# A change to a kernel

A Trainium2 kernel in Tile for eight cores. Each change is traced through the code before it is run; then its result is given, and at the end why.

## The inputs

From the reference program:

~~~python
kernel_name = 'mk_xattn_ffn_d2_seqx_r4_0787e5'
~~~

The reference program's inputs, by name, type and shape, before any split over the cores:

~~~text
x: bfloat16 [2, 1024, 256]
ctx_1024: bfloat16 [2, 77, 256]
L0_xattn_Wq: bfloat16 [256, 16, 64]
L0_xattn_Wk: bfloat16 [256, 16, 64]
L0_xattn_Wv: bfloat16 [256, 16, 64]
L0_xattn_scale_q: bfloat16 [64]
L0_xattn_scale_k: bfloat16 [64]
L0_xattn_Wo: bfloat16 [16, 64, 256]
L0_xattn_bo: bfloat16 [256]
L0_ffn_router_w: bfloat16 [256, 8]
L0_ffn_w_in: bfloat16 [8, 256, 256]
L0_ffn_b_in: bfloat16 [8, 256]
L0_ffn_w_out: bfloat16 [8, 256, 256]
L0_ffn_b_out: bfloat16 [8, 256]
L1_xattn_W: bfloat16 [256, 512]
L1_xattn_b: bfloat16 [256]
L1_ffn_router_w: bfloat16 [8, 256]
L1_ffn_router_b: bfloat16 [8]
L1_ffn_w1: bfloat16 [8, 1024, 256]
L1_ffn_b1: bfloat16 [8, 1024]
L1_ffn_w2: bfloat16 [8, 256, 1024]
L1_ffn_b2: bfloat16 [8, 256]
~~~

## The kernel

This version passes the check below.

~~~python
import concourse.bass as bass
import concourse.tile as tile
from concourse import mybir
BF = mybir.dt.bfloat16
F32 = mybir.dt.float32
ALU = mybir.AluOpType
ACT = mybir.ActivationFunctionType
AX = mybir.AxisListType
P = 128
NT = 2
TOK = 256
D = 256
NH = 16
DH = 64
NK = 77
E = 8
EPS_LN = 1e-5
EPS_RMS = 1e-6
GROUPS = [list(range(8))]
def input_shard_spec():
    all8 = ("core_a", "core_b", "hbm")
    return {
        "x": ("core_a", ("core_b", "hbm"), None),
        "ctx_1024": ("core_a", None, None),
        "L1_ffn_w1": (all8, None, None),
        "L1_ffn_w2": (all8, None, None),
    }
class Need:
    def __init__(self, *keys, **res):
        self.keys, self.res = keys, res
class Cost:
    def __init__(self, pe=0.0, act=0.0, dve=0.0, pool=0.0, lat=0.0, key=None, rel=None):
        self.pe, self.act, self.dve, self.pool, self.lat = pe, act, dve, pool, lat
        self.key, self.rel = key, rel or {}
class Sched:
    def __init__(self, res):
        self.streams, self.done = [], {}
        self.res = {k: [0.0] * n for k, n in res.items()}
        self.clk = dict(pe=0.0, act=0.0, dve=0.0, pool=0.0)
    def add(self, prio, gen, ready=0.0):
        self.streams.append([prio, len(self.streams), ready, gen, next(gen)])
    def ready(self, s):
        t = s[2]
        for k in s[4].keys:
            if k not in self.done:
                return None
            t = max(t, self.done[k])
        for r, n in s[4].res.items():
            free = sorted(self.res[r])
            if len(free) < n:
                return None
            t = max(t, free[n - 1])
        return t
    def run(self):
        while self.streams:
            cand = []
            for s in self.streams:
                r = self.ready(s)
                if r is not None:
                    cand.append((max(r, self.clk["pe"]), s[0], s[1], s))
            assert cand, "no stream can go on"
            now, _, _, s = min(cand, key=lambda c: c[:3])
            for r, n in s[4].res.items():
                self.res[r] = sorted(self.res[r])[n:]
            if now > self.clk["pe"] + 0.4:
                self.awake(now - self.clk["pe"] - 0.3)
            c = next(s[3])
            t = now
            if c.pe:
                t = self.clk["pe"] = now + c.pe
                t += 0.1
            for e in ("act", "dve", "pool"):
                w = getattr(c, e)
                if w:
                    t = self.clk[e] = max(t, self.clk[e]) + w
                    t += 0.06
            t += c.lat
            for r, n in c.rel.items():
                self.res[r] += [t] * n
            if c.key is not None:
                self.done[c.key] = t
            s[2] = t
            try:
                s[4] = next(s[3])
            except StopIteration:
                self.streams.remove(s)
def kernel(tc, ins, outs):
    nc = tc.nc
    from contextlib import ExitStack
    with ExitStack() as ctx:
        const = ctx.enter_context(tc.tile_pool(name="const", bufs=1))
        work = ctx.enter_context(tc.tile_pool(name="work", bufs=2))
        small = ctx.enter_context(tc.tile_pool(name="small", bufs=4))
        hpool = ctx.enter_context(tc.tile_pool(name="hpool", bufs=4))
        psum = ctx.enter_context(
            tc.tile_pool(name="psum", bufs=7, space=bass.MemoryType.PSUM)
        )
        idle = ctx.enter_context(
            tc.tile_pool(name="idle", bufs=1, space=bass.MemoryType.PSUM)
        )
        def ps(shape, dt=F32):
            return psum.tile(shape, dt, tag="ps", name="ps")
        nc.scalar.preload_act_table_set("natural_log_exp_and_others")
        ident = const.tile([P, P], BF, name="ident")
        nc.gpsimd.memset(ident[:], 1.0)
        nc.gpsimd.affine_select(
            out=ident[:], in_=ident[:], compare_op=ALU.is_equal, fill=0.0, base=0,
            pattern=[[-1, P]], channel_multiplier=1,
        )
        negh = const.tile([P, 1], F32, name="negh")
        nc.vector.memset(negh[:], -0.5)
        epsr = const.tile([P, 1], F32, name="epsr")
        nc.vector.memset(epsr[:], EPS_RMS)
        etile = const.tile([P, E], F32, name="etile")
        nc.vector.memset(etile[:], 2.718281828459045)
        ones64 = const.tile([P, P], BF, name="ones64")
        nc.vector.memset(ones64[:], 0.0)
        nc.vector.memset(ones64[0:64, 0:64], 1.0)
        nc.vector.memset(ones64[64:128, 64:128], 1.0)
        inv128 = const.tile([P, P], BF, name="inv128")
        nc.vector.memset(inv128[:], 1.0 / 128)
        onesc = const.tile([P, 1], BF, name="onesc")
        nc.vector.memset(onesc[:], 1.0)
        kTb = const.tile([P, 8, 2, NK], BF, name="kTb")
        nc.vector.memset(kTb[:], 0.0)
        v1 = const.tile([NK, NH, DH + 1], BF, name="v1")
        nc.vector.memset(v1[:, :, DH:DH + 1], 1.0)
        def load_w(name, eng, view, shape):
            t = const.tile(shape, BF, name=name)
            eng.dma_start(out=t[:], in_=view)
            return t
        def qkv_view(name):
            return ins[name][:, :, :].rearrange("(p k) h e -> p k (h e)", k=2)
        wi_v = ins["L0_ffn_w_in"][:, :, :].rearrange("e (p k) h -> p e k h", k=2)
        wo_v = ins["L0_ffn_w_out"][:, :, :].rearrange("e (p m) d -> p e m d", m=2)
        xs = load_w("xs", nc.sync, ins["x"][0, :, :].rearrange("(t p) d -> p t d", p=P), [P, NT, D])
        cs = load_w("cs", nc.scalar, ins["ctx_1024"][0, :, :], [NK, D])
        wk = load_w("wk", nc.sync, qkv_view("L0_xattn_Wk"), [P, 2, 1024])
        wq = load_w("wq", nc.scalar, qkv_view("L0_xattn_Wq"), [P, 2, 1024])
        sqk = const.tile([P, 2], BF, name="sqk")
        for i, nm in enumerate(("L0_xattn_scale_q", "L0_xattn_scale_k")):
            for hh in range(2):
                nc.sync.dma_start(
                    out=sqk[hh * 64:(hh + 1) * 64, i:i + 1],
                    in_=ins[nm][:].unsqueeze(1),
                )
        w1n = load_w(
            "w1n", nc.sync,
            ins["L1_ffn_w1"][0, :, :].rearrange("(p j) d -> p j d", j=8), [P, 8, D],
        )
        wv = load_w("wv", nc.scalar, qkv_view("L0_xattn_Wv"), [P, 2, 1024])
        w2n = load_w(
            "w2n", nc.sync,
            ins["L1_ffn_w2"][0, :, :].rearrange("(q p) h -> p q h", p=P), [P, 2, 1024],
        )
        wo = load_w(
            "wo", nc.sync,
            ins["L0_xattn_Wo"][:, :, :].rearrange("h e d -> (h e) d").rearrange("(c p) d -> p c d", p=P),
            [P, 8, D],
        )
        lw = load_w(
            "lw", nc.sync, ins["L1_xattn_W"][:, :].rearrange("(q p) d -> p q d", p=P), [P, 2, 512]
        )
        win, wout = [], []
        for q in range(2):
            win.append(load_w(f"win{q}", nc.sync, wi_v[:, 4 * q:4 * q + 4], [P, 4, 2, D]))
            wout.append(load_w(f"wout{q}", nc.sync, wo_v[:, 4 * q:4 * q + 4], [P, 4, 2, D]))
        sel = const.tile([P, 8, NK], BF, name="sel")
        nc.vector.tensor_scalar(
            out=sel[:], in0=ident[:, 0:8].unsqueeze(2).to_broadcast([P, 8, NK]),
            scalar1=-1.0, scalar2=None, op0=ALU.mult,
        )
        xnT = const.tile([P, 2, TOK], BF, name="xnT")
        cT = const.tile([P, 2, NK], BF, name="cT")
        qnT = const.tile([P, 8, TOK], BF, name="qnT")
        mts = [[const.tile([P, P], BF, name=f"mt{t}{h}") for h in range(2)] for t in range(NT)]
        for t in range(NT):
            for h in range(2):
                nc.gpsimd.memset(mts[t][h][:], 0.0)
        mT = [const.tile([P, TOK], BF, name=f"mT{h}") for h in range(2)]
        PT = const.tile([NK, 8, 2, TOK], BF, name="PT")
        x1 = const.tile([P, NT, D], F32, name="x1")
        x1T = [const.tile([P, 2, P], BF, name=f"x1T{t}") for t in range(NT)]
        x2 = const.tile([P, NT, D], F32, name="x2")
        x3 = const.tile([P, NT, D], F32, name="x3")
        x3T = const.tile([P, 2, TOK], BF, name="x3T")
        x4 = const.tile([P, NT, D], F32, name="x4")
        yb = [const.tile([P, D], BF, name=f"yb{t}") for t in range(NT)]
        binT = const.tile([P, 2, E], F32, name="binT")
        b1T = const.tile([P, 8, E], F32, name="b1T")
        rw1 = const.tile([P, 2, E], BF, name="rw1")
        lwT = const.tile([P, 4, D], BF, name="lwT")
        mb = const.tile([P, 2, P], BF, name="mb")
        sc = const.tile([P, 1], F32, name="sc")
        wsrc = [const.tile([P, 8, P], BF, name=f"wsrc{i}") for i in range(4)]
        wall = [const.tile([P, 8, 1024], BF, name=f"wall{i}") for i in range(4)]
        S = Sched(dict(ps=7, h0=4, h1=3, h2=3))
        wake = const.tile([P, 2 * P], BF, name="wake")
        nc.vector.memset(wake[:], 0.0)
        wps = idle.tile([P, 2 * P], F32, name="wps")
        def awake(us):
            for _ in range(int(us / 0.14)):
                nc.tensor.matmul(wps[:], lhsT=wake[:, 0:P], rhs=wake[:], start=True, stop=True)
        S.awake = awake
        for k, t in dict(
            x=3.2, ctx=3.4, wk=5.5, wq=7.1, sqk=7.5, w1n=9.0, wv=10.5, w2n=12.0, wo=13.5,
            lw=16.0, win0=18.0, win1=21.0, p0=28.0, p1=34.0, p2=40.0, p3=46.0,
        ).items():
            S.done[k] = t
        def layernorm(xin):
            yield Need()
            st = small.tile([P, 6], F32, name="st")
            nc.vector.bn_stats(out=st[:], in_=xin)
            mv = small.tile([P, 2], F32, name="mv")
            nc.vector.bn_aggr(out=mv[:], in_=st[:])
            ve = small.tile([P, 1], F32, name="ve")
            nc.vector.tensor_scalar_add(out=ve[:], in0=mv[:, 1:2], scalar1=EPS_LN)
            rs = small.tile([P, 1], F32, name="rs")
            nc.gpsimd.tensor_tensor(out=rs[:], in0=ve[:], in1=negh[:], op=ALU.pow)
            yield Cost(dve=0.85, pool=0.6)
            yield Need()
            xn = work.tile([P, D], BF, name="xn", bufs=3)
            nc.vector.tensor_scalar(
                out=xn[:], in0=xin, scalar1=mv[:, 0:1], scalar2=rs[:],
                op0=ALU.subtract, op1=ALU.mult,
            )
            yield Cost(dve=0.3)
            return xn
        def transpose_x(xn, dst, strided, key, rel=0):
            yield Need(ps=1)
            pt = ps([P, 2, P], BF)
            for k in range(2):
                src = xn[:].rearrange("p (a k) -> p k a", k=2)[:, k] if strided else xn[:, k * P:(k + 1) * P]
                nc.tensor.transpose(pt[:, k, :], src, ident[:])
            nc.vector.tensor_copy(out=dst, in_=pt[:])
            yield Cost(pe=0.12, dve=0.2, rel=dict(ps=1 + rel), key=key)
        small_in = {}
        def s_load():
            yield Need("xnT0", "xnT1")
            bob = load_w("bob", nc.gpsimd, ins["L0_xattn_bo"][:].partition_broadcast(P), [P, D])
            rw0 = load_w(
                "rw0", nc.gpsimd,
                ins["L0_ffn_router_w"][:, :].rearrange("(p k) e -> p k e", k=2), [P, 2, E],
            )
            binr = load_w("binr", nc.gpsimd, ins["L0_ffn_b_in"][:, :], [E, D])
            bout = load_w("bout", nc.gpsimd, ins["L0_ffn_b_out"][:, :], [E, D])
            rw1r = load_w("rw1r", nc.gpsimd, ins["L1_ffn_router_w"][:, :], [E, D])
            b1r = load_w("b1r", nc.gpsimd, ins["L1_ffn_b1"][:, :], [E, 1024])
            b2r = load_w("b2r", nc.gpsimd, ins["L1_ffn_b2"][:, :], [E, D])
            lbb = load_w("lbb", nc.gpsimd, ins["L1_xattn_b"][:].partition_broadcast(P), [P, D])
            rb1 = load_w("rb1", nc.gpsimd, ins["L1_ffn_router_b"][:].partition_broadcast(P), [P, E])
            small_in.update(bob=bob, rw0=rw0, binr=binr, bout=bout, rw1r=rw1r, b1r=b1r, b2r=b2r, lbb=lbb, rb1=rb1)
            yield Cost(pool=9.0, key="smalls")
        def s_x(t):
            yield Need("x")
            yield Cost()
            xn = yield from layernorm(xs[:, t, :])
            yield from transpose_x(xn, xnT[:, :, t * P:(t + 1) * P], True, f"xnT{t}")
        def s_c():
            yield Need("ctx", ps=1)
            pt = ps([P, 2, 80], BF)
            for k in range(2):
                nc.tensor.transpose(
                    pt[:, k, 0:NK], cs[:].rearrange("n (a k) -> n k a", k=2)[:, k], ident[0:NK, 0:NK]
                )
            nc.vector.tensor_copy(out=cT[:], in_=pt[:, :, 0:NK])
            yield Cost(pe=0.12, dve=0.15, rel=dict(ps=1), key="cT")
            yield Need("smalls", ps=1)
            mp = ps([P, 2])
            for k in range(2):
                nc.tensor.matmul(
                    mp[:, k:k + 1], lhsT=cs[:, k * P:(k + 1) * P], rhs=onesc[0:NK, :], start=True, stop=True
                )
            nc.vector.tensor_scalar(
                out=mb[:], in0=mp[:].unsqueeze(2).to_broadcast([P, 2, P]), scalar1=1.0 / NK, scalar2=None,
                op0=ALU.mult,
            )
            yield Cost(pe=0.1, dve=0.4, rel=dict(ps=1), key="mb")
        def s_sc():
            yield Need("sqk")
            nc.vector.scalar_tensor_tensor(
                out=sc[:], in0=sqk[:, 0:1], scalar=0.125, in1=sqk[:, 1:2], op0=ALU.mult, op1=ALU.mult
            )
            yield Cost(dve=0.1, key="sc")
        def inv_rms(src, shape):
            n = shape[1] * shape[2]
            sq = work.tile(shape, BF, name="sq")
            nc.scalar.activation(out=sq[:], in_=src, func=ACT.Square)
            return sq
        def inv_rms2(sq, shape):
            sp = ps(shape)
            nc.tensor.matmul(sp[:], lhsT=ones64[:], rhs=sq[:], start=True, stop=True)
            ln = work.tile(shape, F32, name="ln")
            nc.scalar.activation(out=ln[:], in_=sp[:], func=ACT.Ln, scale=1.0 / DH, bias=epsr[:])
            rr = work.tile(shape, F32, name="rr")
            nc.scalar.activation(out=rr[:], in_=ln[:], func=ACT.Exp, scale=-0.5)
            return rr
        def s_q(b):
            yield Need("xnT0", "xnT1", "wq", ps=2)
            qp = ps([P, 2, TOK])
            for i in range(2):
                c = 2 * b + i
                for k in range(2):
                    nc.tensor.matmul(
                        qp[:, i, :], lhsT=wq[:, k, c * P:(c + 1) * P], rhs=xnT[:, k, :],
                        start=(k == 0), stop=(k == 1),
                    )
            sq = inv_rms(qp[:], [P, 2, TOK])
            yield Cost(pe=0.43, act=0.5)
            yield Need()
            rr = inv_rms2(sq, [P, 2, TOK])
            nc.vector.tensor_tensor(out=qnT[:, 2 * b:2 * b + 2], in0=qp[:], in1=rr[:], op=ALU.mult)
            yield Cost(pe=0.21, act=1.05, dve=0.6, rel=dict(ps=2), key=f"q{b}")
        def s_k(b):
            yield Need("cT", "wk", ps=2)
            kp = ps([P, 4, NK])
            for i in range(4):
                c = 4 * b + i
                for k in range(2):
                    nc.tensor.matmul(
                        kp[:, i, :], lhsT=wk[:, k, c * P:(c + 1) * P], rhs=cT[:, k, :],
                        start=(k == 0), stop=(k == 1),
                    )
            sq = inv_rms(kp[:], [P, 4, NK])
            yield Cost(pe=0.35, act=0.4)
            yield Need("sc")
            rr = inv_rms2(sq, [P, 4, NK])
            for hh in range(2):
                pr = slice(hh * 64, hh * 64 + 64)
                nc.vector.scalar_tensor_tensor(
                    out=kTb[pr, 4 * b:4 * b + 4, hh, :], in0=kp[pr], scalar=sc[pr], in1=rr[pr],
                    op0=ALU.mult, op1=ALU.mult,
                )
            yield Cost(pe=0.13, act=0.8, dve=0.8, rel=dict(ps=2), key=f"k{b}")
        def s_v(b):
            yield Need("cT", "wv", ps=1)
            vp = ps([NK, 512])
            for k in range(2):
                nc.tensor.matmul(
                    vp[:], lhsT=cT[:, k, :], rhs=wv[:, k, b * 512:(b + 1) * 512],
                    start=(k == 0), stop=(k == 1),
                )
            nc.scalar.copy(
                out=v1[:, 8 * b:8 * b + 8, 0:DH], in_=vp[:].rearrange("n (h e) -> n h e", e=DH)
            )
            yield Cost(pe=0.43, act=0.5, rel=dict(ps=1), key=f"v{b}")
        def s_max(t, b):
            yield Need(f"q{b}", f"k{b // 2}", ps=1)
            sp = ps([P, 2, 2, NK])
            for i in range(2):
                c = 2 * b + i
                nc.tensor.matmul(
                    sp[:, i], lhsT=qnT[:, c, t * P:(t + 1) * P], rhs=kTb[:, c], start=True, stop=True,
                )
            nc.vector.reduce_max(
                out=mts[t][b // 2][:, 4 * (b % 2):4 * (b % 2) + 4],
                in_=sp[:].rearrange("p i j n -> p (i j) n"), axis=AX.X,
            )
            yield Cost(pe=0.14, dve=0.42, rel=dict(ps=1), key=f"m{t}{b}")
        def s_mT(t, h):
            yield Need(f"m{t}{2 * h}", f"m{t}{2 * h + 1}", ps=1)
            pt = ps([P, P], BF)
            nc.tensor.transpose(pt[:], mts[t][h][:], ident[:])
            nc.vector.tensor_copy(out=mT[h][:, t * P:(t + 1) * P], in_=pt[:])
            yield Cost(pe=0.06, dve=0.15, rel=dict(ps=1), key=f"mT{t}{h}")
        def s_p(c):
            h = c // 4
            yield Need(f"mT0{h}", f"mT1{h}", ps=1)
            sp = ps([NK, 2, TOK])
            for j in range(2):
                nc.tensor.matmul(sp[:, j, :], lhsT=kTb[:, c, j, :], rhs=qnT[:, c, :], start=True, stop=False)
                nc.tensor.matmul(
                    sp[:, j, :], lhsT=sel[:, 2 * (c % 4) + j, :], rhs=mT[h][:], start=False, stop=True
                )
            nc.scalar.activation(out=PT[:, c], in_=sp[:], func=ACT.Exp)
            if c == 7:
                dummy = small.tile([1, 1], F32, name="dummy")
                nc.scalar.activation(out=dummy[:], in_=PT[0:1, 7, 1, 0:1], func=ACT.Gelu_apprx_tanh)
            yield Cost(pe=0.43, act=0.5 if c < 7 else 2.0, rel=dict(ps=1), key=f"P{c}")
        def s_o(t):
            on = work.tile([P, NH, DH], BF, name="on")
            for hl in (range(0, 6), range(6, 12), range(12, 16)):
                n = len(hl)
                yield Need(*[f"P{c}" for c in range(hl[0] // 2, hl[-1] // 2 + 1)], "v0", "v1", ps=1)
                op = ps([P, n, DH + 1])
                for i, h in enumerate(hl):
                    nc.tensor.matmul(
                        op[:, i, :], lhsT=PT[:, h // 2, h % 2, t * P:(t + 1) * P], rhs=v1[:, h, :],
                        start=True, stop=True,
                    )
                rz = small.tile([P, 6], F32, name="rz")
                nc.vector.reciprocal(out=rz[:, 0:n], in_=op[:, :, DH])
                nc.vector.tensor_tensor(
                    out=on[:, hl[0]:hl[0] + n, :], in0=op[:, :, 0:DH],
                    in1=rz[:, 0:n].unsqueeze(2).to_broadcast([P, n, DH]), op=ALU.mult,
                )
                yield Cost(pe=0.04 * n, dve=0.2 + 0.07 * n, rel=dict(ps=1), lat=-0.6)
            oT = work.tile([P, 8, P], BF, name="oT")
            onf = on[:].rearrange("p h e -> p (h e)")
            for g in range(2):
                yield Need(ps=1)
                pt = ps([P, 4, P], BF)
                for c in range(4):
                    nc.tensor.transpose(pt[:, c, :], onf[:, (4 * g + c) * P:(4 * g + c + 1) * P], ident[:])
                if g == 0:
                    nc.vector.tensor_copy(out=oT[:, 0:4], in_=pt[:])
                    yield Cost(pe=0.22, dve=0.35, rel=dict(ps=1), lat=-0.3)
                else:
                    nc.scalar.copy(out=oT[:, 4:8], in_=pt[:])
                    yield Cost(pe=0.22, act=0.5, rel=dict(ps=1))
            yield Need("wo", "smalls", ps=1)
            ap_ = ps([P, D])
            nc.tensor.matmul(ap_[:], lhsT=ident[:], rhs=xs[:, t, :], start=True, stop=False)
            nc.tensor.matmul(ap_[:], lhsT=inv128[:], rhs=small_in["bob"][:], start=False, stop=False)
            for c in range(8):
                nc.tensor.matmul(ap_[:], lhsT=oT[:, c, :], rhs=wo[:, c, :], start=False, stop=(c == 7))
            nc.scalar.copy(out=x1[:, t, :], in_=ap_[:])
            yield Cost(pe=1.07, lat=0.05)
            xn = yield from layernorm(ap_[:])
            yield from transpose_x(xn, x1T[t][:], True, f"x1T{t}", rel=1)
        def s_route(t, xkey, xT, rw, rbias, name, brow, addto):
            yield Need(xkey, "smalls", "bT", ps=1)
            rw, brow = small_in.get(rw, rw1), small_in[brow]
            rbias = small_in.get(rbias)
            lp = ps([P, E])
            for k in range(2):
                nc.tensor.matmul(lp[:], lhsT=xT[:, k, :], rhs=rw[:, k, :], start=(k == 0), stop=(k == 1))
            lg = small.tile([P, E], F32, name="lg")
            if rbias is None:
                nc.vector.tensor_copy(out=lg[:], in_=lp[:])
            else:
                nc.vector.tensor_tensor(out=lg[:], in0=lp[:], in1=rbias[:], op=ALU.add)
            mx = small.tile([P, 8], F32, name="mx")
            nc.vector.max(out=mx[:], in_=lg[:])
            df = small.tile([P, E], F32, name="df")
            nc.vector.tensor_scalar(out=df[:], in0=lg[:], scalar1=mx[:, 0:1], scalar2=None, op0=ALU.subtract)
            pe = small.tile([P, E], F32, name="pe")
            nc.gpsimd.tensor_tensor(out=pe[:], in0=etile[:], in1=df[:], op=ALU.pow)
            yield Cost(pe=0.06, dve=0.5, pool=1.65, lat=0.1, rel=dict(ps=1))
            yield Need()
            sm = small.tile([P, 1], F32, name="sm")
            nc.vector.reduce_sum(out=sm[:], in_=pe[:], axis=AX.X)
            gm = small.tile([P, E], F32, name="gm")
            nc.vector.scalar_tensor_tensor(
                out=gm[:], in0=lg[:], scalar=mx[:, 1:2], in1=pe[:], op0=ALU.is_ge, op1=ALU.mult
            )
            rs = small.tile([P, 1], F32, name="rsm")
            nc.vector.reciprocal(out=rs[:], in_=sm[:])
            gate = small.tile([P, E], F32, name="gate")
            nc.vector.tensor_scalar(out=gate[:], in0=gm[:], scalar1=rs[:], scalar2=None, op0=ALU.mult)
            gates[name] = gate
            gb = small.tile([P, E], BF, name="gb")
            nc.vector.tensor_copy(out=gb[:], in_=gate[:])
            yield Cost(dve=0.6, key=name)
            yield Need(ps=1)
            pt = ps([E, P], BF)
            nc.tensor.transpose(pt[:], gb[:], ident[:])
            gT = small.tile([E, P], BF, name="gT")
            nc.vector.tensor_copy(out=gT[:], in_=pt[:])
            yield Cost(pe=0.06, dve=0.15, rel=dict(ps=1))
            yield Need(ps=1)
            bp = ps([P, D])
            nc.tensor.matmul(bp[:], lhsT=gT[:], rhs=brow[:], start=True, stop=True)
            key = addto(t, bp[:], None)
            yield Cost(pe=0.11, dve=0.4, rel=dict(ps=1), key=key)
        gates = {}
        count = {}
        def adder(name, base, acc, total, final):
            def add(t, src, scalar):
                n = count[name, t] = count.get((name, t), 0) + 1
                out = acc[:, t, :] if n < total or final is None else final[t][:]
                in1 = (base if n == 1 else acc)[:, t, :]
                if scalar is None:
                    nc.vector.tensor_tensor(out=out, in0=src, in1=in1, op=ALU.add)
                else:
                    nc.vector.scalar_tensor_tensor(
                        out=out, in0=src, scalar=scalar, in1=in1, op0=ALU.mult, op1=ALU.add
                    )
                return f"{name}{t}" if n == total else None
            return add
        add0 = adder("x2", x1, x2, 9, None)
        add1 = adder("y", x3, x4, 17, yb)
        def s_f0(t, e):
            yield Need(f"x1T{t}", "bT", f"win{e // 4}", ps=1, h0=1)
            wi = win[e // 4][:, e % 4]
            hp = ps([P, 2, P])
            for m in range(2):
                for k in range(2):
                    nc.tensor.matmul(
                        hp[:, m, :], lhsT=wi[:, k].rearrange("p (a m) -> p m a", m=2)[:, m],
                        rhs=x1T[t][:, k, :], start=(k == 0), stop=(k == 1),
                    )
            hT = hpool.tile([P, 2, P], BF, name="hT0")
            for m in range(2):
                nc.scalar.activation(
                    out=hT[:, m, :], in_=hp[:, m, :], func=ACT.Gelu_apprx_tanh, bias=binT[:, m, e:e + 1]
                )
            yield Cost(pe=0.22, act=0.51, rel=dict(ps=1))
            yield Need(f"g0{t}", ps=1)
            yp = ps([P, D])
            for m in range(2):
                nc.tensor.matmul(
                    yp[:], lhsT=hT[:, m, :], rhs=wout[e // 4][:, e % 4, m, :],
                    start=(m == 0), stop=(m == 1),
                )
            key = add0(t, yp[:], gates[f"g0{t}"][:, e:e + 1])
            yield Cost(pe=0.22, dve=0.4, rel=dict(ps=1, h0=1), key=key)
        def s_l1(t):
            yield Need("lwT", "mb", f"x2{t}", ps=2)
            lp = ps([P, D])
            for k in range(2):
                nc.tensor.matmul(lp[:], lhsT=mb[:, k, :], rhs=lwT[:, 2 + k, :], start=(k == 0), stop=False)
            nc.tensor.matmul(lp[:], lhsT=inv128[:], rhs=small_in["lbb"][:], start=False, stop=False)
            yield Cost(pe=0.33, lat=-0.4)
            xn = yield from layernorm(x2[:, t, :])
            x2T = work.tile([P, 2, P], BF, name="x2T")
            yield Need()
            pt = ps([P, 2, P], BF)
            for k in range(2):
                nc.tensor.transpose(pt[:, k, :], xn[:, k * P:(k + 1) * P], ident[:])
            nc.vector.tensor_copy(out=x2T[:], in_=pt[:])
            yield Cost(pe=0.12, dve=0.2, rel=dict(ps=1))
            yield Need()
            for k in range(2):
                nc.tensor.matmul(lp[:], lhsT=x2T[:, k, :], rhs=lwT[:, k, :], start=False, stop=(k == 1))
            nc.vector.tensor_tensor(out=x3[:, t, :], in0=lp[:], in1=x2[:, t, :], op=ALU.add)
            yield Cost(pe=0.22, dve=0.4, rel=dict(ps=1))
            xn = yield from layernorm(x3[:, t, :])
            yield from transpose_x(xn, x3T[:, :, t * P:(t + 1) * P], False, f"x3T{t}")
        def s_f1(half, e, ts):
            n = len(ts) * P
            tag = f"h{len(ts)}"
            tok = slice(ts[0] * P, ts[0] * P + n)
            per = 512 // n
            w1v = wall[2 * half][:, e].rearrange("p (k i h) -> p k i h", k=2, i=4)
            w2v_ = wall[2 * half + 1][:, e].rearrange("p (i d) -> p i d", i=4)
            yield Need(*[f"x3T{t}" for t in ts], f"p{2 * half}", "bT", ps=4 // per, **{tag: 1})
            hT = hpool.tile([P, 4, n], BF, name="hT1", tag=tag, bufs=3)
            for g in range(4 // per):
                hp = ps([P, per, n])
                for i in range(per):
                    j = g * per + i
                    for k in range(2):
                        nc.tensor.matmul(
                            hp[:, i, :], lhsT=w1v[:, k, j, :], rhs=x3T[:, k, tok],
                            start=(k == 0), stop=(k == 1),
                        )
                for i in range(per):
                    j = g * per + i
                    nc.scalar.activation(
                        out=hT[:, j, :], in_=hp[:, i, :], func=ACT.Gelu_apprx_tanh,
                        bias=b1T[:, 4 * half + j, e:e + 1],
                    )
            yield Cost(
                pe=8 * 0.0004167 * n, act=4 * (0.358 if n == 256 else 0.251),
                lat=-0.4 if n == 256 else 0, rel=dict(ps=4 // per),
            )
            for ti, t in enumerate(ts):
                yield Need(f"g1{t}", f"p{2 * half + 1}", ps=1)
                yp = ps([P, D])
                for j in range(4):
                    nc.tensor.matmul(
                        yp[:], lhsT=hT[:, j, ti * P:(ti + 1) * P], rhs=w2v_[:, j, :],
                        start=(j == 0), stop=(j == 3),
                    )
                key = add1(t, yp[:], gates[f"g1{t}"][:, e:e + 1])
                rel = dict(ps=1)
                lat = -0.56
                if ti == len(ts) - 1:
                    rel[tag] = 1
                    lat = 0
                yield Cost(pe=0.43, dve=0.4, lat=lat, rel=rel, key=key)
        def s_w1(half):
            yield Need("w1n", ps=1)
            pt = ps([P, 2, 4, P], BF)
            for k in range(2):
                for i in range(4):
                    nc.tensor.transpose(pt[:, k, i, :], w1n[:, 4 * half + i, k * P:(k + 1) * P], ident[:])
            nc.vector.tensor_copy(out=wsrc[2 * half][:], in_=pt[:].rearrange("p k i h -> p (k i) h"))
            yield Cost(pe=0.44, dve=0.6, rel=dict(ps=1), key=f"ws{2 * half}")
        def s_w2(half):
            w2v = w2n[:].rearrange("p q (a j) -> p q j a", j=8)
            yield Need("w2n", ps=1)
            pt = ps([P, 4, 2, P], BF)
            for i in range(4):
                for q in range(2):
                    nc.tensor.transpose(pt[:, i, q, :], w2v[:, q, 4 * half + i], ident[:])
            nc.vector.tensor_copy(out=wsrc[2 * half + 1][:], in_=pt[:].rearrange("p i q h -> p (i q) h"))
            yield Cost(pe=0.44, dve=0.6, rel=dict(ps=1), key=f"ws{2 * half + 1}")
        def s_bc():
            yield Need("ws0", "ws1", "ws2", "ws3")
            with tc.collective(
                replica_groups=GROUPS, shared_outs=[w[:] for w in wall], sems=4
            ) as cc:
                incs = []
                for i in range(4):
                    incs.append(cc.remote_dma_broadcast_einops(
                        wall[i][:], wsrc[i][:].rearrange("p a b -> p (a b)"),
                        remote_sem=cc.sems[i], repeat="R p f -> S p R f",
                    ))
                for i in range(4):
                    cc.wait_inc(cc.sems[i], incs[i], acquire=[wall[i][:]])
            yield Cost()
        def s_small():
            yield Need("smalls", ps=1)
            pt = ps([P, 12, E], BF)
            for m in range(2):
                nc.tensor.transpose(
                    pt[:, m, :], small_in["binr"][:].rearrange("e (a m) -> e m a", m=2)[:, m], ident[0:E, 0:E]
                )
            for j in range(8):
                nc.tensor.transpose(
                    pt[:, 2 + j, :], small_in["b1r"][:].rearrange("e (a j) -> e j a", j=8)[:, j], ident[0:E, 0:E]
                )
            for k in range(2):
                nc.tensor.transpose(pt[:, 10 + k, :], small_in["rw1r"][:, k * P:(k + 1) * P], ident[0:E, 0:E])
            nc.vector.tensor_copy(out=binT[:], in_=pt[:, 0:2])
            nc.vector.tensor_copy(out=b1T[:], in_=pt[:, 2:10])
            nc.vector.tensor_copy(out=rw1[:], in_=pt[:, 10:12])
            yield Cost(pe=0.4, dve=0.4, rel=dict(ps=1), key="bT")
        def s_lw():
            yield Need("lw", ps=1)
            pt = ps([P, 4, 2, P], BF)
            for kk in range(4):
                for q in range(2):
                    nc.tensor.transpose(pt[:, kk, q, :], lw[:, q, kk * P:(kk + 1) * P], ident[:])
            nc.vector.tensor_copy(out=lwT[:], in_=pt[:].rearrange("p a q e -> p a (q e)"))
            yield Cost(pe=0.44, dve=0.6, rel=dict(ps=1), key="lwT")
        for t in range(NT):
            S.add(0, s_x(t))
        S.add(1, s_c())
        S.add(1, s_sc())
        S.add(0.5, s_load())
        for b in range(2):
            S.add(2, s_k(b))
        for b in range(4):
            S.add(3 + b * 0.1, s_q(b))
            for t in range(NT):
                S.add(4 + b * 0.1, s_max(t, b))
        for h in range(2):
            for t in range(NT):
                S.add(2.5, s_mT(t, h))
        for c in range(8):
            S.add(5 + 0.1 * c, s_p(c))
        for b in range(2):
            S.add(4.5, s_v(b))
        for half in range(2):
            S.add(2.2, s_w1(half))
            S.add(2.2, s_w2(half))
        S.add(2.2, s_bc())
        S.add(7, s_small())
        S.add(7.5, s_lw())
        for t in range(NT):
            S.add(6 + 0.5 * t, s_o(t))
            S.add(10 + t, s_route(t, f"x1T{t}", x1T[t], "rw0", None, f"g0{t}", "bout", add0))
            for e in range(E):
                S.add(20 + 10 * t + e, s_f0(t, e))
            S.add(12 + t, s_l1(t))
            S.add(14 + t, s_route(t, f"x3T{t}", x3T[:, :, t * P:(t + 1) * P], "rw1", "rb1", f"g1{t}", "b2r", add1))
        units = (
            [(0, e, [0]) for e in range(6)]
            + [(0, e, [0, 1]) for e in range(6, 8)]
            + [(0, e, [1]) for e in range(4)]
            + [(1, e, [0, 1]) for e in range(8)]
            + [(0, e, [1]) for e in range(4, 6)]
        )
        for i, u in enumerate(units):
            S.add(50 + i, s_f1(*u))
        ET = mybir.EngineType
        with tc.manual_schedule(engines={ET.PE, ET.Activation, ET.DVE, ET.Pool}):
            S.run()
        ov = outs[0][:, :, :].rearrange("b s d -> (b s) d").rearrange("(r t p) d -> t p r d", t=NT, p=P)
        ev = [const.tile([P, 8, D], BF, name=f"ev{t}", tag=("wq", "wk")[t]) for t in range(NT)]
        with tc.collective(
            replica_groups=GROUPS, shared_outs=[e_[:] for e_ in ev], sems=2
        ) as cc:
            incs = []
            for t in range(NT):
                incs.append(cc.remote_dma_broadcast_einops(
                    ev[t][:], yb[t][:], remote_sem=cc.sems[t], repeat="R p f -> S p R f"
                ))
            for t in range(NT):
                cc.wait_inc(cc.sems[t], incs[t], acquire=[ev[t][:]])
        for t in range(NT):
            nc.sync.dma_start(out=ov[t], in_=ev[t][:])
~~~

## The check

Each version is built for the chip and then run in the instruction-level simulator with its race detector on. The run must end, and the outputs must be finite and agree with the reference within bounds. A version can fail by a data race, a semaphore race, a deadlock, NaN or inf, wrong values, a read of memory that it has not written, or a refusal by the build. The simulator fills memory that was never written with NaN and refuses most reads of bytes that still belong to an earlier tile. Tile gives a tile its slot at its first write; tiles of one tag take their slots in the order in which the code first writes them, while other ready work may be reordered; a deadlock over slots is found when the kernel is built.

## Change 1, to the kernel above

~~~diff
--- before.py
+++ after.py
@@ -64,6 +64,7 @@
                 self.res[r] = sorted(self.res[r])[n:]
             if now > self.clk["pe"] + 0.4:
                 self.awake(now - self.clk["pe"] - 0.3)
+                self.clk["pe"] = now - 0.3
             c = next(s[3])
             t = now
             if c.pe:
@@ -101,6 +102,8 @@
         def ps(shape, dt=F32):
             return psum.tile(shape, dt, tag="ps", name="ps")
         nc.scalar.preload_act_table_set("natural_log_exp_and_others")
+        wake = const.tile([P, 2 * P], BF, name="wake")
+        nc.vector.memset(wake[:], 0.0)
         ident = const.tile([P, P], BF, name="ident")
         nc.gpsimd.memset(ident[:], 1.0)
         nc.gpsimd.affine_select(
@@ -194,17 +197,15 @@
         sc = const.tile([P, 1], F32, name="sc")
         wsrc = [const.tile([P, 8, P], BF, name=f"wsrc{i}") for i in range(4)]
         wall = [const.tile([P, 8, 1024], BF, name=f"wall{i}") for i in range(4)]
-        S = Sched(dict(ps=7, h0=4, h1=3, h2=3))
-        wake = const.tile([P, 2 * P], BF, name="wake")
-        nc.vector.memset(wake[:], 0.0)
+        S = Sched(dict(ps=7, rms=3, h0=4, h1=3, h2=3))
         wps = idle.tile([P, 2 * P], F32, name="wps")
         def awake(us):
-            for _ in range(int(us / 0.14)):
+            for _ in range(int(us / 0.22)):
                 nc.tensor.matmul(wps[:], lhsT=wake[:, 0:P], rhs=wake[:], start=True, stop=True)
         S.awake = awake
         for k, t in dict(
-            x=3.2, ctx=3.4, wk=5.5, wq=7.1, sqk=7.5, w1n=9.0, wv=10.5, w2n=12.0, wo=13.5,
-            lw=16.0, win0=18.0, win1=21.0, p0=28.0, p1=34.0, p2=40.0, p3=46.0,
+            x=2.3, ctx=2.5, wk=4.3, wq=5.9, sqk=7.6, wv=7.5, w1n=9.1, w2n=10.7, wo=12.6,
+            lw=13.4, win0=17.0, win1=20.0, p0=26.0, p1=32.0, p2=38.0, p3=44.0,
         ).items():
             S.done[k] = t
         def layernorm(xin):
@@ -284,19 +285,19 @@
             yield Cost(dve=0.1, key="sc")
         def inv_rms(src, shape):
             n = shape[1] * shape[2]
-            sq = work.tile(shape, BF, name="sq")
+            sq = work.tile(shape, BF, name="sq", bufs=3)
             nc.scalar.activation(out=sq[:], in_=src, func=ACT.Square)
             return sq
         def inv_rms2(sq, shape):
             sp = ps(shape)
             nc.tensor.matmul(sp[:], lhsT=ones64[:], rhs=sq[:], start=True, stop=True)
-            ln = work.tile(shape, F32, name="ln")
+            ln = work.tile(shape, F32, name="ln", bufs=3)
             nc.scalar.activation(out=ln[:], in_=sp[:], func=ACT.Ln, scale=1.0 / DH, bias=epsr[:])
-            rr = work.tile(shape, F32, name="rr")
+            rr = work.tile(shape, F32, name="rr", bufs=3)
             nc.scalar.activation(out=rr[:], in_=ln[:], func=ACT.Exp, scale=-0.5)
             return rr
         def s_q(b):
-            yield Need("xnT0", "xnT1", "wq", ps=2)
+            yield Need("xnT0", "xnT1", "wq", ps=2, rms=1)
             qp = ps([P, 2, TOK])
             for i in range(2):
                 c = 2 * b + i
@@ -310,9 +311,9 @@
             yield Need()
             rr = inv_rms2(sq, [P, 2, TOK])
             nc.vector.tensor_tensor(out=qnT[:, 2 * b:2 * b + 2], in0=qp[:], in1=rr[:], op=ALU.mult)
-            yield Cost(pe=0.21, act=1.05, dve=0.6, rel=dict(ps=2), key=f"q{b}")
+            yield Cost(pe=0.21, act=1.05, dve=0.6, rel=dict(ps=2, rms=1), key=f"q{b}")
         def s_k(b):
-            yield Need("cT", "wk", ps=2)
+            yield Need("cT", "wk", ps=2, rms=1)
             kp = ps([P, 4, NK])
             for i in range(4):
                 c = 4 * b + i
@@ -331,7 +332,7 @@
                     out=kTb[pr, 4 * b:4 * b + 4, hh, :], in0=kp[pr], scalar=sc[pr], in1=rr[pr],
                     op0=ALU.mult, op1=ALU.mult,
                 )
-            yield Cost(pe=0.13, act=0.8, dve=0.8, rel=dict(ps=2), key=f"k{b}")
+            yield Cost(pe=0.13, act=0.8, dve=0.8, rel=dict(ps=2, rms=1), key=f"k{b}")
         def s_v(b):
             yield Need("cT", "wv", ps=1)
             vp = ps([NK, 512])
~~~

### Trace

1. The diff, in order.
 - `Sched.run` gains `self.clk["pe"] = now - 0.3` after `self.awake(...)`. It touches only the Python clock.
 - `wake` and its memset move up to just after the table preload. It is the same `[P, 2 * P]` BF tile in `const`.
 - `Sched` gains `rms=3`; `awake` divides by 0.22 instead of 0.14; the estimates for `x`, `ctx`, `wk` and others change.
 - Tags `sq`, `ln` and `rr` go from 2 to 3 slots.
 - `s_q` and `s_k` take `rms=1` in their first `Need` and give it back with `rel=dict(ps=2, rms=1)`.

2. The clock. Can it run backwards or spoil the choice of streams? The branch runs only if `now > clk + 0.4`, so `now - 0.3` exceeds the old clock by more than 0.1. With old clock 0 and `now = 2.3`, `awake(2.0)` issues int(2.0/0.22) = 9 matmuls and the clock becomes 2.0. If the step has `pe=0`, as `s_x`'s bare `Cost()` does, the clock stays at 2.0. The old code left it at 0 and filled the same gap again. The clock only grows, and only emission order and the number of filler matmuls depend on it.

3. The filler matmuls. They write `wps`, `[P, 2 * P]` F32 = 1024 B, the single slot of `idle`. `psum` takes 7 banks and `idle` 1, making 8 in all. No instruction reads `wps`, and each matmul has `start=True, stop=True`. The only other operand is `wake`, whose `nc.vector.memset(wake[:], 0.0)` now comes even earlier, under the same name and well before `S.run()`. Nothing here is unwritten or shared with another engine.

4. Does the new resource starve the model, so that `assert cand` fires? A stream takes `rms` and two `ps` together, so none holds one while waiting for the other.
 - `s_k(0)` and `s_k(1)` can hold 2 `rms` and 4 `ps` from about 4.3 while waiting for `"sc"`. `s_sc` needs only `sqk` (7.6) and no resource, so it proceeds.
 - One `s_q` can take the third `rms` and 2 more `ps`, leaving 1 `ps`. Its second stage is `yield Need()`, so it always ends and returns both.
 - The six streams (two k, four q) therefore all drain; the last ones find `rms` entries returned by earlier ones. The key `rms` exists in the dict given to `Sched`, so neither lookup fails.

5. Real slots for `sq`. The tile is written by ACT `Square` in stage one and last read by the `ones64` matmul in stage two. Can four be live in program order? Each live one lies inside a held `rms`, of which there are 3, and the tag has 3 slots. The fourth stream's stage one is emitted only after some stream's stage two, whose reader of `sq` is already in the PE order. The ACT write that needs the slot thus waits on earlier-emitted work only, and no cycle forms. This is tighter than the old text, where 7 `ps` admitted three pairs against two `sq` slots.

6. `ln` and `rr`: both are written and read within one stage, emitted without a yield. `ln` is read by the `Exp`, and `rr` by the closing vector operation. One generation is live at a time in program order, and extra slots merely allow overlap.

7. PSUM slots under a different order. `qp` or `kp` plus `sp` are the two `ps`, both returned after the last vector read is emitted. Single-tile steps (`s_max`, `s_v`, `s_p`, `s_mT`) match one `ps` each. `s_o` keeps `ap_` and returns it through `rel=1`. `s_l1` holds `lp` and `pt`. `s_f1` takes `4 // per`: 1 for n=128 and 2 for n=256. `self.res[r] += ...` runs only after the step was emitted, so at most 7 tiles are live in program order. The two `s_o` holders and two `s_l1` holders reach at most 2 + 4 = 6, so one remains.

8. Tags without a modelled resource, since new estimates may reorder streams. `xn` has 3 slots; its users for a given t follow one another (`s_x`, `s_o`, `s_l1`), so at most 2 are live. `on`, `oT` and `x2T` have two users and two slots. `gate` has four routes and 4 slots. `hT0` is bounded by `h0=4`; `h1` and `h2` are bounded by 3 against `bufs=3`. None overflows under any order.

9. Keys preset by time rather than by a write. `p0=26.0` lets `s_f1` go, yet `wall` is written by `s_bc`. Could a `wall` read be emitted before the broadcast? `s_bc` waits on `ws0` to `ws3`, which come from `w1n` (9.1) and `w2n` (10.7), each taking one `ps` at priority 2.2. `s_f1` cannot be chosen before modelled time 26 and has priority 50 or more. On a tie at the PE clock, 2.2 wins, and single `ps` slots free up throughout the interval. `s_bc` therefore precedes. Apart from `p1` to `p3`, the other preset keys (`wv`, `win0`, and so on) name DMAs issued before `S.run()`, so dependencies track their true arrival.

10. Space, per partition. The three extra slots add 1024 + 2048 + 2048 = 5120 B. Const tiles, with `wall` 65536 and `ev` reusing `wq`/`wk`, come to about 155.4 kB. The small inputs add 5.2 kB, `work` 26.1 kB, `small` about 3.4 kB and `hpool` 11.3 kB, near 201.4 kB. The Trainium skill gives about 208 KiB usable (212,992 B), so over 11 kB remains. Any buffers of the collectives are not printed.

11. Numerics. `adder` chooses base or accumulator by count, so a different expert order only permutes fp32 additions. The totals 9 and 17 still fire once per t, since no contributor was added or removed. The Gelu preload after `s_p(7)` is only a timing aid.

12. Collectives. `s_bc` still follows its four `wsrc` writes, and each of the four sends keeps its own `cc.sems[i]`. No wait or increment was altered. The output collective is outside the changed order.

13. Weighing. No step leaves a fault. The riskiest new access is the third concurrent `sq` write, closed by `rms=3` matching `bufs=3` and by the release in the stage that reads it. Next is the wider reordering, closed by the keys and slot counts. The forecast is that the changed kernel builds, ends and agrees with the reference.

Verdict before the run: it passes the check (chance of passing: 92 in 100).

### Result

The version passed the check.

## Why change 1 passed

A near version deadlocked:

~~~text
concourse.bass_interp.DeadlockException: Deadlock detected!
Tile sq_302 (needed by I-303, InstActivation from kernel.py::289) is waiting for a slot of tag 'sq' (without tag= or offset=, a tile's tag is its name) of pool 'work' (bufs=2); all of that tag's slots are held by sq_256, sq_273.
If the tiles on a line above must be live at the same time, raise bufs= for their tag or give some of them another tag.
Core 0, ins I-306, InstMatmult from kernel.py::293 deadlocked waiting for instruction I-303, InstActivation from kernel.py::289 to complete in instruction I-306
[cut]
~~~

From that version to this one:

~~~diff
--- before.py
+++ after.py
@@ -198,5 +198,5 @@
         wsrc = [const.tile([P, 8, P], BF, name=f"wsrc{i}") for i in range(4)]
         wall = [const.tile([P, 8, 1024], BF, name=f"wall{i}") for i in range(4)]
-        S = Sched(dict(ps=7, h0=4, h1=3, h2=3))
+        S = Sched(dict(ps=7, rms=3, h0=4, h1=3, h2=3))
         wps = idle.tile([P, 2 * P], F32, name="wps")
         def awake(us):
@@ -286,5 +286,5 @@
         def inv_rms(src, shape):
             n = shape[1] * shape[2]
-            sq = work.tile(shape, BF, name="sq")
+            sq = work.tile(shape, BF, name="sq", bufs=3)
             nc.scalar.activation(out=sq[:], in_=src, func=ACT.Square)
             return sq
@@ -292,11 +292,11 @@
             sp = ps(shape)
             nc.tensor.matmul(sp[:], lhsT=ones64[:], rhs=sq[:], start=True, stop=True)
-            ln = work.tile(shape, F32, name="ln")
+            ln = work.tile(shape, F32, name="ln", bufs=3)
             nc.scalar.activation(out=ln[:], in_=sp[:], func=ACT.Ln, scale=1.0 / DH, bias=epsr[:])
-            rr = work.tile(shape, F32, name="rr")
+            rr = work.tile(shape, F32, name="rr", bufs=3)
             nc.scalar.activation(out=rr[:], in_=ln[:], func=ACT.Exp, scale=-0.5)
             return rr
         def s_q(b):
-            yield Need("xnT0", "xnT1", "wq", ps=2)
+            yield Need("xnT0", "xnT1", "wq", ps=2, rms=1)
             qp = ps([P, 2, TOK])
             for i in range(2):
@@ -312,7 +312,7 @@
             rr = inv_rms2(sq, [P, 2, TOK])
             nc.vector.tensor_tensor(out=qnT[:, 2 * b:2 * b + 2], in0=qp[:], in1=rr[:], op=ALU.mult)
-            yield Cost(pe=0.21, act=1.05, dve=0.6, rel=dict(ps=2), key=f"q{b}")
+            yield Cost(pe=0.21, act=1.05, dve=0.6, rel=dict(ps=2, rms=1), key=f"q{b}")
         def s_k(b):
-            yield Need("cT", "wk", ps=2)
+            yield Need("cT", "wk", ps=2, rms=1)
             kp = ps([P, 4, NK])
             for i in range(4):
@@ -333,5 +333,5 @@
                     op0=ALU.mult, op1=ALU.mult,
                 )
-            yield Cost(pe=0.13, act=0.8, dve=0.8, rel=dict(ps=2), key=f"k{b}")
+            yield Cost(pe=0.13, act=0.8, dve=0.8, rel=dict(ps=2, rms=1), key=f"k{b}")
         def s_v(b):
             yield Need("cT", "wv", ps=1)
~~~

The easiest place to break is the tag `sq`. A stream writes `sq` in its first stage, and the `ones64` matmul reads it in the second, across a yield. Now `rms=1` in both `Need` lines, `rel=dict(ps=2, rms=1)` and `rms=3` admit three such streams, matched by `bufs=3`. A fourth stage one is emitted only after some stage two.

The near version has no `rms` and two `sq` slots, but 7 `ps` admit three streams of `ps=2`. Its message fits: I-303 (`Square`) needs a slot for sq_302 while sq_256 and sq_273 hold both, and I-306 (`ones64` matmul) waits for I-303. Likely sq_256 and sq_273 are the two `s_k`, held by `Need("sc")` behind `sqk=7.6`, and sq_302 an `s_q` ready at `wq=5.9`. Its second stage needs nothing, so its matmul goes out ahead of theirs on PE, and the reads that would free a slot stand behind it.

The deciding rule, from the message and code: where tiles live across a yield in the fixed order outnumber their tag's slots, the reads that free a slot must not stand behind an instruction that waits for that slot. The kernel before the change also has two slots, and by its printed costs an `s_q` enters as a third stream at `wq=7.1`. With `sqk=7.5`, however, both `s_k` second stages come before that `s_q`'s second stage, so their `ones64` matmuls go first on PE and free the slots.

On a chip. No chip run of this version is shown, and a pass in the simulator leaves that open.

The trace in hindsight. The forecast was right. Step 5 decided it: three holders, three slots, and the old text's "three pairs against two `sq` slots" is the count behind the near version's deadlock; the count alone does not deadlock, since the kernel before the change passes with it. Step 4 also names the `s_k` pair held by `"sc"`. One number is off, in step 10: "`small` about 3.4 kB". The tags' four slots come to 2160 B, or 2944 B with each tile padded to 32 B; the total is then near 200.9 kB instead of 201.4, and the margin claim stands. Step 6 is right that `ln` and `rr` need no third slot for order. The result settles the slot and `wall` ordering doubts of steps 7 to 9 in the check; the collectives' unprinted buffers in step 10 fit too.

To carry over. When a change to a hand-made schedule's time estimates or clock can admit more streams, count for each tag the tiles live across a yield against its `bufs`, and check that the number of streams that use it, keys that make those streams follow one another, or a modelled resource, acquired at the write and returned after the last read, caps them at that number, or else that the reads that free a slot do not stand behind an instruction that waits for that slot.
